# # Sparse graph-attention kernel: per-tile neighbour listing and gathers for the late groups, with the engine schedules reordered to match

A Trainium2 kernel in raw Bass, reviewed for correctness before it was run.

## The reference

~~~python
import numpy as np
import jax
import jax.numpy as jnp
def _softmax(x, axis=-1):
    return jax.nn.softmax(x, axis=axis)
def _gelu(x):
    return jax.nn.gelu(x, approximate=True)
def _silu(x):
    return jax.nn.silu(x)
def _sigmoid(x):
    return jax.nn.sigmoid(x)
def _layernorm(x, axis=-1, eps=1e-5):
    m = jnp.mean(x, axis=axis, keepdims=True)
    v = jnp.var(x, axis=axis, keepdims=True)
    return (x - m) / jnp.sqrt(v + eps)
def _scatter_add(tgt, idx, src, axis=0):
    return tgt.at[idx].add(src)
def _segment_sum(src, seg, n):
    return jax.ops.segment_sum(src, seg, n)
kernel_name = 'mk_adj_preln_d1_adj_256_ce24c2'
def setup_inputs(seed: int = 0):
    np.random.seed(seed)
    _w = jnp.asarray
    def _rec_inputs():
        import jax
        import jax.numpy as jnp
        _gk = jax.random.key(seed)
        x = -0.000929 + 1 * jax.random.normal(jax.random.fold_in(_gk, 1), (8192, 256), jnp.float32)
        _a = jax.random.bernoulli(jax.random.fold_in(_gk, 2), 0.000488281, (8192, 8192))
        adj = _a.astype(jnp.int32)
        return x, adj
    x, adj = _rec_inputs()
    def _L0_gnn_setup():
        import jax, jax.numpy as jnp
        import numpy as np
        N, IN_F, H, D = (4096, 256, 4, 64)
        NEG_SLOPE = 0.2
        key = jax.random.key(seed)
        ks = jax.random.split(key, 8)
        s_w = 1.0 / np.sqrt(H * D)
        s_u = 1.0
        return {'inputs': jax.random.normal(ks[0], (N, IN_F), jnp.float32), 'adj_mat': jax.random.randint(ks[1], (N, N), 0, 2, jnp.int32), 'weight': jax.random.normal(ks[2], (IN_F, H * D), jnp.float32) * s_w, 'weight_u': jax.random.normal(ks[3], (H, D, 1), jnp.float32) * s_u, 'weight_v': jax.random.normal(ks[4], (H, D, 1), jnp.float32) * s_u, 'bias': jax.random.normal(ks[5], (1, H * D), jnp.float32) * s_w, 'proj_w': jax.random.normal(ks[6], (H * D, IN_F), jnp.float32) * (1.0 / np.sqrt(IN_F)), 'proj_b': jax.random.normal(ks[7], (H * D,), jnp.float32) * (1.0 / np.sqrt(IN_F))}
    _L0_gnn_all = _L0_gnn_setup()
    _L0_gnn_in = {k: v for k, v in _L0_gnn_all.items() if k in ('weight', 'weight_u', 'weight_v', 'bias', 'proj_w', 'proj_b', )}
    del _L0_gnn_all
    return {
        "x": x,
        "adj": adj,
        "L0_gnn_weight": _L0_gnn_in["weight"],
        "L0_gnn_weight_u": _L0_gnn_in["weight_u"],
        "L0_gnn_weight_v": _L0_gnn_in["weight_v"],
        "L0_gnn_bias": _L0_gnn_in["bias"],
        "L0_gnn_proj_w": _L0_gnn_in["proj_w"],
        "L0_gnn_proj_b": _L0_gnn_in["proj_b"],
    }
def reference(x, adj, L0_gnn_weight, L0_gnn_weight_u, L0_gnn_weight_v, L0_gnn_bias, L0_gnn_proj_w, L0_gnn_proj_b):
    import jax
    import jax.numpy as jnp
    def _L0_gnn_ref(inputs, adj_mat, weight, weight_u, weight_v, bias, proj_w, proj_b):
        import jax, jax.numpy as jnp
        import numpy as np
        N, IN_F, H, D = (4096, 256, 4, 64)
        NEG_SLOPE = 0.2
        support = (inputs @ weight).reshape(-1, H, D).transpose(1, 0, 2)
        f1 = jnp.einsum('hnd,hd->hn', support, weight_u[..., 0])[:, None, :]
        f2 = jnp.einsum('hnd,hd->hn', support, weight_v[..., 0])[:, :, None]
        scores = jax.nn.leaky_relu(f1 + f2, NEG_SLOPE)
        masked = scores * adj_mat.astype(scores.dtype)
        mask = masked != 0
        neg_inf = jnp.asarray(-jnp.inf, masked.dtype)
        m = jnp.max(jnp.where(mask, masked, neg_inf), axis=2, keepdims=True)
        m = jnp.where(jnp.isfinite(m), m, jnp.zeros_like(m))
        e = jnp.where(mask, jnp.exp(masked - m), jnp.zeros_like(masked))
        denom = e.sum(axis=2, keepdims=True)
        attn = jnp.where(denom > 0, e / jnp.where(denom > 0, denom, 1.0), jnp.zeros_like(e))
        out = jnp.einsum('hnm,hmd->hnd', attn, support)
        out = out.transpose(1, 0, 2).reshape(-1, H * D)
        out = out + bias
        out = out + inputs @ proj_w.T + proj_b
        return out
    h = jnp.maximum(_layernorm(x, axis=-1), 0.0)
    x = x + _L0_gnn_ref(h, adj, L0_gnn_weight, L0_gnn_weight_u, L0_gnn_weight_v, L0_gnn_bias, L0_gnn_proj_w, L0_gnn_proj_b)
    return x
_drawn_inputs = setup_inputs
def setup_inputs(seed=0):
    import zlib
    import numpy as np
    out = dict(_drawn_inputs(seed))
    spreads = {}
    factors = {}
    for name, (base, spread) in spreads.items():
        noise = np.random.default_rng([zlib.crc32(name.encode()), seed]).standard_normal(out[name].shape)
        drawn = base * np.exp(spread * noise) if base else spread * noise
        out[name] = jnp.asarray(drawn.astype(out[name].dtype))
    for name, factor in factors.items():
        out[name] = (out[name] * factor).astype(out[name].dtype)
    return out
~~~

## The kernel before

This version passed the check below.

Parts that the change does not touch are left out, as marked.

~~~python
from contextlib import ExitStack
import concourse.bass as bass
from concourse import mybir
ALU = mybir.AluOpType
ACT = mybir.ActivationFunctionType
F32 = mybir.dt.float32
BF16 = mybir.dt.bfloat16
I32 = mybir.dt.int32
U32 = mybir.dt.uint32
AX_X = mybir.AxisListType.X
P = 128
SLOTS = 16
OWN = 5
SPILL = SLOTS - OWN
BLOCKS = OWN + 1
BITS = 8
LOAD = 4
UNITS = 4
HELD = 6
GS = 2
RING = 3
FIRST = 16
LAST = 16383
NEG = -1e30
SLOPE = 0.2
EPS = 1e-5
class Steps:
    def __init__(self, sem):
        self.sem, self.n = sem, 0
    def __call__(self, ins):
        ins.then_inc(self.sem, 1)
        self.n += 1
        return self.n
def gat_kernel(nc, x, adj, weight, weight_u, weight_v, bias, proj_wT, proj_b, out):
    N, D = x.shape
    H, HD = weight_u.shape[0], weight_u.shape[1]
    HF = H * HD
    KC = D // P
    TILES = N // P
    WORDS = N // BITS
    UT = BITS // UNITS
    BANKS = WORDS // 512
    CANDS = 64
    SEG = WORDS // (CANDS // 8)
    ROW = HF + H
    LOADS = TILES // LOAD
    assert 2 * N - 1 == LAST and LOADS == FIRST
    groups = [(t, GS) for t in range(0, TILES, GS)]
    G = len(groups)
    LATE = G - 2
    counts = [2, 1] * (G // 2 - 2) + [2] * 3
    counts += [0] * (G + 2 - len(counts))
    assert sum(counts) == TILES - FIRST and counts[LATE] == GS and counts[LATE + 1] == 0
    picks = [list(range(FIRST + sum(counts[:g]), FIRST + sum(counts[:g + 1]))) for g in range(G + 2)]
    for g in range(1, G - 1):
        assert FIRST + sum(counts[:g]) >= groups[g][0] + groups[g][1]
    AHEAD = [g for g in range(1, LATE) if FIRST + sum(counts[:g - 1]) >= groups[g][0] + GS]
    gathers = [sum(BLOCKS * groups[q][1] for q in range(g % RING, g + 1, RING)) for g in range(G)]
    R_OFF, R_ROW, R_F2, R_F1 = SLOTS, SLOTS + 1, SLOTS + 2, SLOTS + 2 + H
    REC = R_F1 + H
    SENT = R_F1 - OWN
    E_OFF, E_ROW, E_F2 = R_OFF - OWN, R_ROW - OWN, R_F2 - OWN
    with ExitStack() as ctx:
        def sb(name, shape, dt=F32):
            return ctx.enter_context(nc.sbuf_tensor(name, shape, dt))
        def ps(name, shape):
            return ctx.enter_context(nc.psum_tensor(name, shape, F32))
        def sem(name):
            return ctx.enter_context(nc.semaphore(name))
        table = nc.dram_tensor("support_table", (N, ROW), F32, kind="Internal").ap()
        adj_raw = sb("adj_raw", [P, HELD, UT, WORDS], I32)
        base = sb("base", [P, TILES, HF])
        record = sb("record", [P, TILES, REC])
        seg_top = sb("seg_top", [P, CANDS // 8])
        spilled = sb("spilled", [P, TILES], BF16)
        spare = sb("spare", [P, 4, HF])
        WIDE = RING * GS * BLOCKS * ROW
        att = sb("att", [P, WIDE])
        gathered = att[:, :].rearrange("p (r b k c) -> p r b k c", r=RING, b=GS, k=BLOCKS)
        XN = 2 * LOAD * D
        x_in = att[:, 0:XN].rearrange("p (b i d) -> p b i d", b=2, i=LOAD)
        xhat = att[:, XN:2 * XN].rearrange("p (b i d) -> p b i d", b=2, i=LOAD)
        SN = 2 * 2 * LOAD * ROW
        stage = att[:, 2 * XN:2 * XN + SN].rearrange("p (b h i c) -> p b h i c", b=2, h=2, i=LOAD)
        assert 2 * XN + SN <= WIDE
        uv_tmp = spare[:].rearrange("p (q c) d -> p q c d", q=2)
        ident = sb("ident", [P, P])
# ... lines 88 to 121 left out
        held = sb("held", [P, GS, SPILL])
        slot_pen = sb("slot_pen", [P, RING, GS, SPILL])
        mid = sb("mid", [P, GS])
        reach = sb("reach", [P, GS])
        distance = sb("distance", [P, GS, P])
        onehot = sb("onehot", [P, 2, GS, P])
        onehotT = sb("onehotT", [P, RING, GS, P])
        edge_rec = sb("edge_rec", [P, 2, GS, SENT])
        edge_slot = sb("edge_slot", [P, GS])
        slot_hot = sb("slot_hot", [P, 2, GS, SPILL])
        slot_nbr = sb("slot_nbr", [P, GS, SPILL])
        edge_nbr = sb("edge_nbr", [P, GS])
        idx = sb("idx", [P, RING, GS, BLOCKS], U32)
        score = sb("score", [P, GS, BLOCKS, H])
        void = sb("void", [P, GS, BLOCKS, H])
# ... lines 137 to 251 left out
        POOL_CONSTS = 18
        W_LOADS = 2 * KC + 4
# ... lines 254 to 309 left out
        def _(pe):
# ... lines 311 to 327 left out
            def pack_places(t):
                if buffer_of(t) == 1 and t == FIRST + 1:
                    pe.wait_ge(s_staged, TILES)
                elif t > 0:
                    pe.wait_ge(s_words_seen, t if t <= FIRST else t - 1)
                for k in range(BANKS):
                    nc.tensor.matmul(ps_words[buffer_of(t)][:, k * 512:(k + 1) * 512], ones_row[:],
                                     place[:, k * 512:(k + 1) * 512], start=True, stop=False)
            def pack_unit(t, u):
                n = UNITS * t + u
                pe.wait_ge(s_adj_in[n % HELD], 16 * (n // HELD + 1))
                for s in range(UT):
                    for k in range(BANKS):
                        mm = nc.tensor.matmul(ps_words[buffer_of(t)][:, k * 512:(k + 1) * 512],
                                              pack_w[:, u * UT + s, :], adj_low[:, n % HELD, s, k * 512:(k + 1) * 512],
                                              start=False, stop=(u == UNITS - 1 and s == UT - 1))
                mm.then_inc(s_adj_used, 1)
            pe.wait_ge(s_pool_const, POOL_CONSTS)
            pe.wait_ge(s_dve_const, 9)
            pack_places(0)
            for u in range(UNITS):
                pack_unit(0, u)
            pe.wait_ge(s_w_in, 16 * W_LOADS)
            pe.wait_ge(s_uv, 2 * KC)
            for g in range(LOADS):
                for q in range(LOAD + 1):
# ... lines 354 to 359 left out
                    if q > 0:
                        pack_unit(g + 1, q - 1)
            def offsets(g):
                first, size = groups[g]
                pe.wait_ge(s_spilled, g + 1)
                if g > 0:
# ... lines 366 to 369 left out
            def edge_records(g):
                first, size = groups[g]
                pe.wait_ge(s_onehot, g + 1)
                pe.wait_ge(s_filed, g + 1)
                for b in range(size):
                    mm = nc.tensor.matmul(ps_rec[:, b], onehot[:, g % 2, b], record[:, first + b, OWN:R_F1],
                                          start=True, stop=True)
                mm.then_inc(s_rec, 1)
            def row_scores(g):
                pe.wait_ge(s_score, g + 1)
                for b in range(groups[g][1]):
                    mm = nc.tensor.matmul(ps_row[:, b].rearrange("p k h -> p (k h)"), onehotT[:, g % RING, b],
                                          score_slot[:, b].rearrange("p k h -> p (k h)"), start=True, stop=True)
                mm.then_inc(s_row, 1)
            def edge_refs(g):
                pe.wait_ge(s_ref, g + 1)
                for b in range(groups[g][1]):
                    mm = nc.tensor.matmul(ps_ref[:, b], onehot[:, g % 2, b], row_ref[:, b], start=True, stop=True)
                mm.then_inc(s_refe, 1)
            def aggregate(g, b):
                if g > 0:
                    last, n = groups[g - 1]
                    pe.wait_ge(s_out, last + min(b, n - 1) + 1)
                pe.wait_ge(s_weighted, groups[g][0] + b + 1)
                for k in range(BLOCKS):
                    mm = nc.tensor.matmul(ps_agg[:, b, 0:ROW], ident[:] if k < OWN else onehotT[:, g % RING, b],
                                          gathered[:, g % RING, b, k], start=(k == 0), stop=(k == BLOCKS - 1))
                mm.then_inc(s_agg, 1)
            pe.wait_ge(s_staged, TILES)
            pack_places(FIRST + 1)
            for u in range(UNITS):
                pack_unit(FIRST + 1, u)
            for g in range(LATE):
                if g not in AHEAD:
                    offsets(g)
                if g in AHEAD:
                    edge_records(g)
                if g >= 2:
                    aggregate(g - 2, 0)
                if g not in AHEAD:
                    edge_records(g)
                if g > 0:
                    row_scores(g - 1)
                if g >= 2:
                    aggregate(g - 2, 1)
                if g > 0:
                    edge_refs(g - 1)
                if g + 1 in AHEAD:
                    offsets(g + 1)
                for t in picks[g]:
                    if t + 2 < TILES - 1:
                        pack_places(t + 2)
                        for u in range(UNITS):
                            pack_unit(t + 2, u)
            offsets(LATE)
            pack_places(TILES - 1)
            for u in range(UNITS // 2):
                pack_unit(TILES - 1, u)
            aggregate(LATE - 2, 0)
            edge_records(LATE)
            row_scores(LATE - 1)
            aggregate(LATE - 2, 1)
            for u in range(UNITS // 2, UNITS - 1):
                pack_unit(TILES - 1, u)
            edge_refs(LATE - 1)
            pack_unit(TILES - 1, UNITS - 1)
            offsets(LATE + 1)
            aggregate(LATE - 1, 0)
            edge_records(LATE + 1)
            row_scores(LATE)
            aggregate(LATE - 1, 1)
            edge_refs(LATE)
            aggregate(LATE, 0)
            row_scores(LATE + 1)
            edge_refs(LATE + 1)
            aggregate(LATE, 1)
            aggregate(LATE + 1, 0)
            pe.wait_ge(s_check, 1)
            nc.tensor.matmul(ps_list[0:1, 0:1], missed[:, 2:3], ones_f[:], start=True, stop=True)
            nc.tensor.matmul(ps_list[0:1, 64:64 + TILES], ones_b[:], spilled[:], start=True,
                             stop=True).then_inc(s_missed, 1)
            aggregate(LATE + 1, 1)
            pe.wait_ge(s_flag, 1)
            with pe.If(pe.value_load(flag[0:1, 0:1], min_val=0, max_val=1) > 0):
                def spread_f1(n):
                    pe.wait_ge(d_diag, n + 1)
                    nc.tensor.matmul(ps_f1, dn_ones, dn_diag, start=True, stop=True).then_inc(d_f1, 1)
                with pe.Fori(0, TILES) as i:
                    pe.wait_ge(d_base, 6 * i + 4)
                    for c in range(KC):
                        mm = nc.tensor.transpose(ps_list[:, c * P:(c + 1) * P], dn_xhat[:, c * P:(c + 1) * P], ident[:])
                    mm.then_inc(d_xT, 1)
                    pe.wait_ge(d_hT, i + 1)
                    for c in range(KC):
                        mm = nc.tensor.matmul(ps_agg[:, 1, 0:HF], hT[:, 0, c * P:(c + 1) * P], w_all[:, c, 0, 0:HF],
                                              start=(c == 0), stop=(c == KC - 1))
                    mm.then_inc(d_proj, 1)
                    with pe.Fori(0, TILES) as c:
                        spread_f1(2 * TILES * i + c)
                    with pe.Fori(0, TILES) as c:
# ... lines 470 to 481 left out
        def _(act):
# ... lines 483 to 497 left out
            for g in range(LOADS):
                for q in range(LOAD + 1):
                    if q < LOAD:
                        transposed(LOAD * g + q)
                    if q == 1 and g >= 2:
                        act.wait_ge(s_based, LOAD * (g - 1))
                        act.wait_ge(s_rows_out[g % 2], 16 * (g // 2))
                    if q > 0:
                        staged(LOAD * g + q - 1)
                    if q == 2 and g + 1 < LOADS:
                        deviation(g + 1)
                act.wait_ge(s_staged, LOAD * (g + 1))
                act.dma_start(table_v[g], stage[:, g % 2, 1].rearrange("p i c -> p (i c)")).then_inc(s_rows_out[g % 2], 16)
            def clear(g, at=0, size=GS):
                if g >= RING:
                    act.wait_ge(s_agg, groups[g - RING][0] + at + size)
                nc.scalar.activation(gathered[:, g % RING, at:at + size, :, HF:],
                                     row_no[:, 0:size * BLOCKS * H].rearrange("p (b k h) -> p b k h", b=size, k=BLOCKS),
                                     ACT.Copy, scale=0.0, bias=NEG).then_inc(s_cleared, 1)
            def distances(g):
                first, size = groups[g]
                act.wait_ge(s_spilled, g + 1)
                if g > 0:
                    act.wait_ge(s_onehot, g)
                nc.scalar.activation(reach[:, 0:size], spilled[:, first:first + size], ACT.Square, scale=0.5)
                nc.scalar.activation(slot_pen[:, g % RING, 0:size], held[:, 0:size], ACT.Copy, scale=-NEG,
                                     bias=NEG).then_inc(s_slot_pen, 1)
                act.wait_ge(s_offset, g + 1)
# ... lines 526 to 533 left out
            def record_edges(g):
                size = groups[g][1]
                act.wait_ge(s_rec, g + 1)
                if g >= 2:
                    act.wait_ge(s_score, g - 1)
                nc.scalar.activation(edge_rec[:, g % 2, 0:size], ps_rec[:, 0:size], ACT.Copy).then_inc(s_rec_sb, 1)
            def exponential(g):
                size = groups[g][1]
                act.wait_ge(s_shifted, g + 1)
                for b in range(size):
                    last = nc.scalar.activation(gathered[:, g % RING, b, :, HF:], shifted[:, b], ACT.Exp)
                last.then_inc(s_exp, 1)
            distances(0)
            for g in range(LATE):
                record_edges(g)
                if g == 0:
                    for b in range(2):
                        act.wait_ge(s_rows_out[b], 16 * (LOADS // 2))
                    act.wait_ge(s_xhat, TILES)
                    act.wait_ge(s_xT, TILES)
                    act.wait_ge(s_based, TILES)
                    for q in range(RING):
                        clear(q)
                if g > 0 and g + 1 not in AHEAD:
                    exponential(g - 1)
                if g + 1 >= RING:
                    clear(g + 1)
                distances(g + 1)
                if g > 0 and g + 1 in AHEAD:
                    exponential(g - 1)
            clear(LATE + 1, 0, 1)
            record_edges(LATE)
            exponential(LATE - 1)
            clear(LATE + 1, 1, 1)
            distances(LATE + 1)
            record_edges(LATE + 1)
            exponential(LATE)
            exponential(LATE + 1)
            act.wait_ge(s_flag, 1)
            with act.If(act.value_load(flag[0:1, 0:1], min_val=0, max_val=1) > 0):
                with act.Fori(0, TILES) as i:
                    act.wait_ge(d_base, 6 * i + 2)
                    nc.scalar.activation(std[:, 0:1], mean_var[:, 0, 1:2], ACT.Sqrt,
                                         bias=eps_col[:, 0:1]).then_inc(d_std, 1)
                    act.wait_ge(d_xT, i + 1)
                    nc.scalar.activation(hT[:, 0, :], ps_list[:, 0:KC * P], ACT.Relu).then_inc(d_hT, 1)
                    with act.Fori(0, TILES) as c:
                        n = TILES * i + c
# ... lines 582 to 586 left out
        def _(pool):
# ... lines 588 to 611 left out
            const(pool.tensor_tensor(bias_row[:], bias_row[:], projb_row[:], ALU.add))
            assert const.n == POOL_CONSTS
            pool.wait_ge(s_pool_const, POOL_CONSTS)
            for t in range(TILES):
                g, q = t // LOAD, t % LOAD
                if q == 0:
                    pool.wait_ge(s_x_in[g % 2], 16 * (g // 2 + 1))
                pool.tensor_tensor(base[:, t], x_in[:, g % 2, q, :], bias_row[:], ALU.add).then_inc(s_basev, 1)
                pool.wait_ge(s_staged, t + 1)
                pool.tensor_copy(record[:, t, R_F2:].rearrange("p (a h) -> p a h", a=2), stage[:, g % 2, :, q, HF:])
                pool.wait_ge(s_basev, t + 1)
                pool.tensor_tensor(base[:, t], base[:, t], stage[:, g % 2, 0, q, 0:HF], ALU.add).then_inc(s_based, 1)
            for b in range(2):
                pool.wait_ge(s_rows_out[b], 16 * (LOADS // 2))
            def gather(g, b, k):
                pool.indirect_dma_start(gathered[:, g % RING, b, k, :], None, table,
                                        bass.IndirectOffsetOnAxis(idx[:, g % RING, b, k:k + 1], 0),
                                        bounds_check=N - 1, oob_is_err=False).then_inc(s_gather[g % RING], 16)
            def gather_own(g):
                pool.wait_ge(s_idx_own, g + 1)
                pool.wait_ge(s_cleared, g + 1)
                for b in range(groups[g][1]):
                    for k in range(OWN):
                        gather(g, b, k)
            def gather_spill(g):
                pool.wait_ge(s_idx_spill, g + 1)
                for b in range(groups[g][1]):
                    gather(g, b, OWN)
            for g in range(G - 1):
                gather_own(g)
                gather_spill(g)
            for b in range(GS):
                pool.wait_ge(s_idx_own, G + b)
                pool.wait_ge(s_cleared, G + b)
                for k in range(OWN):
                    gather(G - 1, b, k)
            gather_spill(G - 1)
        @block.vector
        def _(dve):
            v = nc.vector
            step = Steps(s_dve)
            const = Steps(s_dve_const)
            def after(n):
                dve.wait_ge(s_dve, n)
            const(v.memset(eps_col[:], EPS))
            const(v.memset(ones_f[:], 1.0))
            const(v.memset(ones_b[:], 1.0))
            const(v.memset(ones_row[:], 1.0))
            const(v.memset(bit_one[:], 1))
            const(v.memset(seg_top[:], 0.0))
            dve.wait_ge(s_pool_const, 11)
            dve.wait_ge(s_dve_const, 6)
            v.tensor_tensor(bit_mask[:], bit_one[:], bit_ramp[:], ALU.logical_shift_left)
            for s in range(BITS):
# ... lines 666 to 680 left out
            const(v.tensor_copy(missed[:, 3:4], ones_f[:]))
            assert const.n == 9
            def pick_words(t, at):
                ps = ps_words[buffer_of(t)]
                dve.wait_ge(s_adj_used, UNITS * (t + 1))
                for s in range(CANDS // 8):
                    last = v.max(cand[:, s * 8:(s + 1) * 8], ps[:, s * SEG:(s + 1) * SEG])
                last.then_inc(s_words_seen, 1)
                dve.wait_ge(s_words_seen, t + 1)
                v.tensor_tensor(seg_top[:], seg_top[:], cand[:, 7::8], ALU.max)
                after(step(v.max(words[:, at, 0:8], cand[:])))
                after(step(v.match_replace(cand_rest[:], words[:, at, 0:8], cand[:], 0.0)))
                return step(v.max(words[:, at, 8:16], cand_rest[:]))
            def split_words(first, size, n):
                k = size * SLOTS
                after(n)
# ... lines 697 to 706 left out
                for b in range(size):
                    t = first + b
                    after(step(v.max(record[:, t, 0:8], codes[:, b])))
                    after(step(v.match_replace(codes_rest[:], record[:, t, 0:8], codes[:, b], 0.0)))
                    n = step(v.max(record[:, t, 8:16], codes_rest[:]))
                return n
            for g in range(LOADS):
                dve.wait_ge(s_x_in[g % 2], 16 * (g // 2 + 1))
# ... lines 715 to 730 left out
                picked = split_words(g, 1, pick_words(g, 0))
            def list_own(g, at=0, size=GS):
                first = groups[g][0] + at
                mine = slice(at, at + size)
                after(picked)
                if g > 0:
                    dve.wait_ge(s_slot_pen, g)
                nbr = record[:, first:first + size, 0:SLOTS]
                n = step(v.tensor_single_scalar(held[:, mine], nbr[:, :, OWN:], 0.0, ALU.is_gt))
                if g >= RING:
                    dve.wait_ge(s_gather[g % RING], 16 * gathers[g - RING])
                v.tensor_scalar(idx[:, g % RING, mine, 0:OWN], nbr[:, :, 0:OWN], -1.0, float(LAST), ALU.mult,
                                ALU.add).then_inc(s_idx_own, 1)
                after(n)
                with nc.allow_low_precision(reason="counts up to 11 are exact"):
                    n = v.tensor_reduce(spilled[:, first:first + size], held[:, mine], AX_X, ALU.add)
                if at + size == GS:
                    n.then_inc(s_spilled, 1)
            def one_hot(g):
                size = groups[g][1]
                dve.wait_ge(s_distance, g + 1)
                for b in range(size):
                    last = v.tensor_scalar(onehot[:, g % 2, b], distance[:, b], reach[:, b:b + 1], None, ALU.is_lt)
                last.then_inc(s_onehot, 1)
            def list_spill(g):
                size = groups[g][1]
                rec = edge_rec[:, g % 2, 0:size]
                hot = slot_hot[:, g % 2, 0:size]
# ... lines 759 to 765 left out
                after(step(v.tensor_reduce(edge_nbr[:, 0:size], slot_nbr[:, 0:size], AX_X, ALU.add)))
                v.tensor_scalar(idx[:, g % RING, 0:size, OWN], edge_nbr[:, 0:size], -1.0, float(LAST), ALU.mult,
                                ALU.add).then_inc(s_idx_spill, 1)
                for b in range(size):
                    v.tensor_scalar(onehotT[:, g % RING, b], row_no[:], rec[:, b, E_ROW:E_ROW + 1], None, ALU.is_equal)
            def scores(g):
                first, size = groups[g]
                rows = gathered[:, g % RING, 0:size]
                sc, vd = score[:, 0:size], void[:, 0:size]
                dve.wait_ge(s_gather[g % RING], 16 * gathers[g])
                f2 = record[:, first:first + size, R_F2:R_F1]
                v.tensor_tensor(sc[:, :, 0:OWN], rows[:, :, 0:OWN, HF:],
                                f2.unsqueeze(2).to_broadcast([P, size, OWN, H]), ALU.add)
                after(step(v.tensor_tensor(sc[:, :, OWN], rows[:, :, OWN, HF:],
                                           edge_rec[:, g % 2, 0:size, E_F2:], ALU.add)))
                flat = sc.rearrange("p b k h -> p (b k h)")
                after(step(v.scalar_tensor_tensor(flat, flat, SLOPE, flat, ALU.mult, ALU.max)))
                vflat = vd.rearrange("p b k h -> p (b k h)")
                after(step(v.tensor_single_scalar(vflat, flat, 0.0, ALU.is_equal)))
                own = row_score[:, 0:size, 0:OWN].rearrange("p b k h -> p b (k h)")
                v.scalar_tensor_tensor(own, vd[:, :, 0:OWN].rearrange("p b k h -> p b (k h)"), NEG,
                                       sc[:, :, 0:OWN].rearrange("p b k h -> p b (k h)"), ALU.mult, ALU.add)
                after(step(v.scalar_tensor_tensor(sc[:, :, OWN], vd[:, :, OWN], NEG, sc[:, :, OWN], ALU.mult,
                                                  ALU.add)))
                v.tensor_tensor(score_slot[:, 0:size],
                                slot_hot[:, g % 2, 0:size].unsqueeze(3).to_broadcast([P, size, SPILL, H]),
                                sc[:, :, OWN].unsqueeze(2).to_broadcast([P, size, SPILL, H]),
                                ALU.mult).then_inc(s_score, 1)
            def row_maximum(g):
                size = groups[g][1]
                dve.wait_ge(s_row, g + 1)
                dve.wait_ge(s_slot_pen, g + 1)
                after(step(v.tensor_tensor(row_score[:, 0:size, OWN:], ps_row[:, 0:size],
                                           slot_pen[:, g % RING, 0:size].unsqueeze(3).to_broadcast(
                                               [P, size, SPILL, H]), ALU.add)))
                after(step(v.tensor_reduce(row_max[:, 0:size], row_score[:, 0:size].rearrange("p b k h -> p b h k"),
                                           AX_X, ALU.max)))
                flat = row_max[:, 0:size].rearrange("p b h -> p (b h)")
                v.scalar_tensor_tensor(row_ref[:, 0:size].rearrange("p b h -> p (b h)"), flat, 0.1 * NEG, flat,
                                       ALU.is_gt, ALU.mult).then_inc(s_ref, 1)
            def shift(g):
                size = groups[g][1]
                dve.wait_ge(s_ref, g + 1)
                if g > 0:
                    dve.wait_ge(s_exp, g)
                v.tensor_tensor(shifted[:, 0:size, 0:OWN], row_score[:, 0:size, 0:OWN],
                                row_ref[:, 0:size].unsqueeze(2).to_broadcast([P, size, OWN, H]), ALU.subtract)
                dve.wait_ge(s_refe, g + 1)
                v.tensor_tensor(shifted[:, 0:size, OWN], score[:, 0:size, OWN], ps_ref[:, 0:size],
                                ALU.subtract).then_inc(s_shifted, 1)
            def weigh(g):
                dve.wait_ge(s_exp, g + 1)
                for b in range(groups[g][1]):
                    rows = gathered[:, g % RING, b]
                    r = rows[:, :, 0:HF].rearrange("p k (h d) -> p k h d", h=H)
                    v.tensor_tensor(r, r, rows[:, :, HF:].unsqueeze(3).to_broadcast([P, BLOCKS, H, HD]),
                                    ALU.mult).then_inc(s_weighted, 1)
            def output(g, b):
                t = groups[g][0] + b
                dve.wait_ge(s_agg, t + 1)
                after(step(v.tensor_single_scalar(denom[:, b], ps_agg[:, b, HF:ROW], 0.5, ALU.max)))
                after(step(v.reciprocal(rdenom[:, b], denom[:, b])))
                for h in range(H):
                    cols = slice(h * HD, (h + 1) * HD)
                    last = v.scalar_tensor_tensor(base[:, t, cols], ps_agg[:, b, cols], rdenom[:, b, h:h + 1],
                                                  base[:, t, cols], ALU.mult, ALU.add)
                last.then_inc(s_out, 1)
            list_own(0)
            for g in range(LATE):
                if g in AHEAD:
                    one_hot(g)
                n = pick_words(picks[g][0], 0)
                if g == 0:
                    dve.wait_ge(s_based, TILES)
                if g in AHEAD:
                    list_spill(g)
                else:
                    one_hot(g)
                if g > 0:
                    scores(g - 1)
                if g not in AHEAD:
                    list_spill(g)
                if g + 1 in AHEAD:
                    list_own(g + 1)
                if g > 0:
                    row_maximum(g - 1)
                if g >= 2:
                    output(g - 2, 0)
                for t in picks[g][1:]:
                    n = pick_words(t, 1)
                if g > 0:
                    shift(g - 1)
                picked = split_words(picks[g][0], len(picks[g]), n)
                if g + 1 not in AHEAD:
                    list_own(g + 1)
                if g >= 2:
                    output(g - 2, 1)
                if g > 0:
                    weigh(g - 1)
            picked = split_words(TILES - 2, 1, pick_words(TILES - 2, 0))
            list_own(LATE + 1, 0, 1)
            one_hot(LATE)
            scores(LATE - 1)
            list_spill(LATE)
            row_maximum(LATE - 1)
            output(LATE - 2, 0)
            shift(LATE - 1)
            output(LATE - 2, 1)
            picked = split_words(TILES - 1, 1, pick_words(TILES - 1, 0))
            list_own(LATE + 1, 1, 1)
            weigh(LATE - 1)
            one_hot(LATE + 1)
            scores(LATE)
            list_spill(LATE + 1)
            row_maximum(LATE)
            output(LATE - 1, 0)
            shift(LATE)
            output(LATE - 1, 1)
            weigh(LATE)
            scores(LATE + 1)
            output(LATE, 0)
            row_maximum(LATE + 1)
            v.tensor_reduce(missed[:, 0:1], record[:, :, SLOTS - 1], AX_X, ALU.max)
            after(step(v.tensor_reduce(missed[:, 1:2], seg_top[:], AX_X, ALU.max)))
            after(step(v.tensor_single_scalar(missed[:, 1:2], missed[:, 1:2], float(WORDS), ALU.is_ge)))
            v.tensor_tensor(missed[:, 2:3], missed[:, 1:2], missed[:, 0:1], ALU.add).then_inc(s_check, 1)
            shift(LATE + 1)
            weigh(LATE + 1)
            output(LATE, 1)
            output(LATE + 1, 0)
            output(LATE + 1, 1)
            dve.wait_ge(s_missed, 1)
            v.tensor_single_scalar(verdict[:, 0:1], ps_list[0:1, 0:1], 0.0, ALU.not_equal)
            after(step(v.tensor_reduce(verdict[:, 1:2], ps_list[0:1, 64:64 + TILES], AX_X, ALU.max)))
            after(step(v.tensor_single_scalar(verdict[:, 2:3], verdict[:, 1:2], float(P), ALU.is_gt)))
            v.tensor_tensor(flag[:], verdict[:, 0:1], verdict[:, 2:3], ALU.max).then_inc(s_flag, 1)
            dve.wait_ge(s_flag, 1)
            with dve.If(dve.value_load(flag[0:1, 0:1], min_val=0, max_val=1) > 0):
                LINKS = [8, 8]
                def dense_scores(i, c, second, link):
                    n = 2 * TILES * i + TILES * second + c
                    v.tensor_copy(dn_adjf, dn_adjp[:, bass.ds(c * P, P)])
                    v.tensor_tensor(dn_diag, ident[:].unsqueeze(1).to_broadcast([P, H, P]),
                                    record[:, bass.ds(c, 1), R_F1:].rearrange("p o h -> p h o").to_broadcast([P, H, P]),
                                    ALU.mult).then_inc(d_diag, 1)
                    dve.wait_ge(d_f1, n + 1)
                    link(v.tensor_tensor(dn_s, ps_f1, record[:, bass.ds(i, 1), R_F2:R_F1].rearrange(
                        "p o h -> p h o").to_broadcast([P, H, P]), ALU.add))
                    link(v.scalar_tensor_tensor(dn_s, dn_s, SLOPE, dn_s, ALU.mult, ALU.max))
                    link(v.tensor_tensor(dn_s, dn_s, dn_adjf.unsqueeze(1).to_broadcast([P, H, P]), ALU.mult))
                    link(v.tensor_scalar(dn_zero, dn_s, 0.0, NEG, ALU.is_equal, ALU.mult))
                    link(v.tensor_tensor(dn_s, dn_s, dn_zero, ALU.add))
                def chain(at, second):
                    n = [0]
                    def link(ins):
                        n[0] += 1
                        ins.then_inc(d_chain[second], 1)
                        dve.wait_ge(d_chain[second], LINKS[second] * at + n[0])
                    return n, link
                with dve.Fori(0, TILES) as i:
                    v.memset(dn_acc, 0.0).then_inc(d_tail, 1)
# ... lines 927 to 953 left out
                    with dve.Fori(0, TILES) as c:
                        n, link = chain(TILES * i + c, 0)
                        dense_scores(i, c, 0, link)
                        link(v.tensor_reduce(dn_part, dn_s, AX_X, ALU.max))
                        link(v.tensor_tensor(dn_max, dn_max, dn_part, ALU.max))
                        link(v.scalar_tensor_tensor(dn_ref, dn_max, 0.1 * NEG, dn_max, ALU.is_gt, ALU.mult))
                        assert n[0] == LINKS[0]
                    with dve.Fori(0, TILES) as c:
                        at = TILES * i + c
# ... lines 963 to 970 left out
                        link(v.tensor_tensor(dn_acc, dn_acc, ps_agg[:, 0, 0:HF], ALU.add))
                        assert n[0] == LINKS[1]
                        dve.sem_inc(d_acc)
                    v.tensor_single_scalar(dn_den, dn_den, 0.5, ALU.max).then_inc(d_tail, 1)
                    dve.wait_ge(d_tail, 8 * i + 6)
                    v.reciprocal(dn_rden, dn_den).then_inc(d_tail, 1)
# ... lines 977 to 982 left out
def kernel(x, adj, L0_gnn_weight, L0_gnn_weight_u, L0_gnn_weight_v, L0_gnn_bias, L0_gnn_proj_w, L0_gnn_proj_b):
# ... lines 984 to 992 left out
    for name, a in given.items():
        a = _np.ascontiguousarray(a)
        arrays[f"in_{name}"] = a
        args.append(nc.dram_tensor(f"in_{name}", a.shape, _mybir.dt.from_np(a.dtype), kind="ExternalInput").ap())
    out = nc.dram_tensor("out", tuple(x.shape), F32, kind="ExternalOutput").ap()
# ... lines 998 to 1001 left out
~~~

## The change

The change shortens the last part of the pipeline, where a group's neighbour lists are ready only just before they are needed. From group `SOLO` on, each of a group's two tiles is listed, cleared and gathered on its own, so that Pool can start five gathers as soon as one tile is known; `listed(g, b)` gives the semaphore count for each half. The spill gathers of a group move between the two halves of the next one. TensorE, ScalarE and VectorE are reordered to fit, `weigh` is split per tile in the tail, and the overflow check moves behind the last weighting.

~~~diff
--- before.py
+++ after.py
@@ -53,9 +53,13 @@
     assert sum(counts) == TILES - FIRST and counts[LATE] == GS and counts[LATE + 1] == 0
     picks = [list(range(FIRST + sum(counts[:g]), FIRST + sum(counts[:g + 1]))) for g in range(G + 2)]
     for g in range(1, G - 1):
         assert FIRST + sum(counts[:g]) >= groups[g][0] + groups[g][1]
-    AHEAD = [g for g in range(1, LATE) if FIRST + sum(counts[:g - 1]) >= groups[g][0] + GS]
+    AHEAD = [g for g in range(G) if FIRST + sum(counts[:max(g - 1, 0)]) >= groups[g][0] + GS]
+    SOLO = len(AHEAD)
+    assert AHEAD == list(range(SOLO)) and RING <= SOLO < LATE
+    def listed(g, b):
+        return g + 1 if g < SOLO else SOLO + GS * (g - SOLO) + b + 1
     gathers = [sum(BLOCKS * groups[q][1] for q in range(g % RING, g + 1, RING)) for g in range(G)]
     R_OFF, R_ROW, R_F2, R_F1 = SLOTS, SLOTS + 1, SLOTS + 2, SLOTS + 2 + H
     REC = R_F1 + H
     SENT = R_F1 - OWN
@@ -398,42 +402,40 @@
             pe.wait_ge(s_staged, TILES)
             pack_places(FIRST + 1)
             for u in range(UNITS):
                 pack_unit(FIRST + 1, u)
+            offsets(0)
             for g in range(LATE):
-                if g not in AHEAD:
+                if g >= SOLO:
                     offsets(g)
-                if g in AHEAD:
+                else:
                     edge_records(g)
-                if g >= 2:
-                    aggregate(g - 2, 0)
-                if g not in AHEAD:
+                for b in range(GS):
+                    if g >= 2:
+                        aggregate(g - 2, b)
+                if g >= SOLO:
                     edge_records(g)
                 if g > 0:
                     row_scores(g - 1)
-                if g >= 2:
-                    aggregate(g - 2, 1)
-                if g > 0:
                     edge_refs(g - 1)
-                if g + 1 in AHEAD:
+                if g + 1 < SOLO:
                     offsets(g + 1)
                 for t in picks[g]:
                     if t + 2 < TILES - 1:
                         pack_places(t + 2)
                         for u in range(UNITS):
                             pack_unit(t + 2, u)
             offsets(LATE)
+            aggregate(LATE - 2, 0)
             pack_places(TILES - 1)
             for u in range(UNITS // 2):
                 pack_unit(TILES - 1, u)
-            aggregate(LATE - 2, 0)
             edge_records(LATE)
             row_scores(LATE - 1)
+            edge_refs(LATE - 1)
+            for u in range(UNITS // 2, UNITS):
+                pack_unit(TILES - 1, u)
             aggregate(LATE - 2, 1)
-            for u in range(UNITS // 2, UNITS - 1):
-                pack_unit(TILES - 1, u)
-            edge_refs(LATE - 1)
-            pack_unit(TILES - 1, UNITS - 1)
             offsets(LATE + 1)
             aggregate(LATE - 1, 0)
             edge_records(LATE + 1)
             row_scores(LATE)
@@ -443,13 +445,13 @@
             row_scores(LATE + 1)
             edge_refs(LATE + 1)
             aggregate(LATE, 1)
             aggregate(LATE + 1, 0)
+            aggregate(LATE + 1, 1)
             pe.wait_ge(s_check, 1)
             nc.tensor.matmul(ps_list[0:1, 0:1], missed[:, 2:3], ones_f[:], start=True, stop=True)
             nc.tensor.matmul(ps_list[0:1, 64:64 + TILES], ones_b[:], spilled[:], start=True,
                              stop=True).then_inc(s_missed, 1)
-            aggregate(LATE + 1, 1)
             pe.wait_ge(s_flag, 1)
             with pe.If(pe.value_load(flag[0:1, 0:1], min_val=0, max_val=1) > 0):
                 def spread_f1(n):
                     pe.wait_ge(d_diag, n + 1)
@@ -553,15 +555,19 @@
                     act.wait_ge(s_xT, TILES)
                     act.wait_ge(s_based, TILES)
                     for q in range(RING):
                         clear(q)
-                if g > 0 and g + 1 not in AHEAD:
+                if g + 1 >= SOLO:
+                    for b in range(GS):
+                        clear(g + 1, b, 1)
+                elif g + 1 >= RING:
+                    clear(g + 1)
+                if g + 1 < SOLO:
+                    distances(g + 1)
+                if g > 0:
                     exponential(g - 1)
-                if g + 1 >= RING:
-                    clear(g + 1)
-                distances(g + 1)
-                if g > 0 and g + 1 in AHEAD:
-                    exponential(g - 1)
+                if g + 1 >= SOLO:
+                    distances(g + 1)
             clear(LATE + 1, 0, 1)
             record_edges(LATE)
             exponential(LATE - 1)
             clear(LATE + 1, 1, 1)
@@ -626,26 +632,26 @@
             def gather(g, b, k):
                 pool.indirect_dma_start(gathered[:, g % RING, b, k, :], None, table,
                                         bass.IndirectOffsetOnAxis(idx[:, g % RING, b, k:k + 1], 0),
                                         bounds_check=N - 1, oob_is_err=False).then_inc(s_gather[g % RING], 16)
-            def gather_own(g):
-                pool.wait_ge(s_idx_own, g + 1)
-                pool.wait_ge(s_cleared, g + 1)
-                for b in range(groups[g][1]):
+            def gather_own(g, *only):
+                for b in only or range(groups[g][1]):
+                    pool.wait_ge(s_idx_own, listed(g, b))
+                    pool.wait_ge(s_cleared, listed(g, b))
                     for k in range(OWN):
                         gather(g, b, k)
             def gather_spill(g):
                 pool.wait_ge(s_idx_spill, g + 1)
                 for b in range(groups[g][1]):
                     gather(g, b, OWN)
-            for g in range(G - 1):
+            for g in range(SOLO):
                 gather_own(g)
-                gather_spill(g)
-            for b in range(GS):
-                pool.wait_ge(s_idx_own, G + b)
-                pool.wait_ge(s_cleared, G + b)
-                for k in range(OWN):
-                    gather(G - 1, b, k)
+                if g + 1 < SOLO:
+                    gather_spill(g)
+            for g in range(SOLO, G):
+                gather_own(g, 0)
+                gather_spill(g - 1)
+                gather_own(g, 1)
             gather_spill(G - 1)
         @block.vector
         def _(dve):
             v = nc.vector
@@ -812,11 +818,11 @@
                                 row_ref[:, 0:size].unsqueeze(2).to_broadcast([P, size, OWN, H]), ALU.subtract)
                 dve.wait_ge(s_refe, g + 1)
                 v.tensor_tensor(shifted[:, 0:size, OWN], score[:, 0:size, OWN], ps_ref[:, 0:size],
                                 ALU.subtract).then_inc(s_shifted, 1)
-            def weigh(g):
+            def weigh(g, *only):
                 dve.wait_ge(s_exp, g + 1)
-                for b in range(groups[g][1]):
+                for b in only or range(groups[g][1]):
                     rows = gathered[:, g % RING, b]
                     r = rows[:, :, 0:HF].rearrange("p k (h d) -> p k h d", h=H)
                     v.tensor_tensor(r, r, rows[:, :, HF:].unsqueeze(3).to_broadcast([P, BLOCKS, H, HD]),
                                     ALU.mult).then_inc(s_weighted, 1)
@@ -831,34 +837,44 @@
                                                   base[:, t, cols], ALU.mult, ALU.add)
                 last.then_inc(s_out, 1)
             list_own(0)
             for g in range(LATE):
-                if g in AHEAD:
+                due = [t for t in picks[g] if g + 1 >= SOLO and t < groups[g + 2][0]]
+                if 0 < g < SOLO:
                     one_hot(g)
                 n = pick_words(picks[g][0], 0)
+                if due:
+                    picked = split_words(due[0], 1, n)
+                    list_own(g + 1, due[0] % GS, 1)
                 if g == 0:
                     dve.wait_ge(s_based, TILES)
-                if g in AHEAD:
+                if g == 0 or g >= SOLO:
+                    one_hot(g)
+                else:
                     list_spill(g)
-                else:
-                    one_hot(g)
                 if g > 0:
                     scores(g - 1)
-                if g not in AHEAD:
+                if g == 0 or g >= SOLO:
                     list_spill(g)
-                if g + 1 in AHEAD:
+                if g + 1 < SOLO:
                     list_own(g + 1)
-                if g > 0:
-                    row_maximum(g - 1)
+                elif groups[g + 1][0] < picks[g][0]:
+                    list_own(g + 1, 0, 1)
                 if g >= 2:
                     output(g - 2, 0)
+                if g > 0:
+                    row_maximum(g - 1)
                 for t in picks[g][1:]:
-                    n = pick_words(t, 1)
+                    n = pick_words(t, 0 if due else 1)
                 if g > 0:
                     shift(g - 1)
-                picked = split_words(picks[g][0], len(picks[g]), n)
-                if g + 1 not in AHEAD:
-                    list_own(g + 1)
+                if due:
+                    for t in picks[g][1:]:
+                        picked = split_words(t, 1, n)
+                        if t in due:
+                            list_own(g + 1, t % GS, 1)
+                else:
+                    picked = split_words(picks[g][0], len(picks[g]), n)
                 if g >= 2:
                     output(g - 2, 1)
                 if g > 0:
                     weigh(g - 1)
@@ -869,30 +885,32 @@
             list_spill(LATE)
             row_maximum(LATE - 1)
             output(LATE - 2, 0)
             shift(LATE - 1)
-            output(LATE - 2, 1)
+            weigh(LATE - 1, 0)
             picked = split_words(TILES - 1, 1, pick_words(TILES - 1, 0))
             list_own(LATE + 1, 1, 1)
-            weigh(LATE - 1)
+            weigh(LATE - 1, 1)
             one_hot(LATE + 1)
+            output(LATE - 2, 1)
             scores(LATE)
             list_spill(LATE + 1)
             row_maximum(LATE)
             output(LATE - 1, 0)
             shift(LATE)
+            weigh(LATE, 0)
             output(LATE - 1, 1)
-            weigh(LATE)
+            weigh(LATE, 1)
             scores(LATE + 1)
             output(LATE, 0)
             row_maximum(LATE + 1)
+            shift(LATE + 1)
+            weigh(LATE + 1)
+            output(LATE, 1)
             v.tensor_reduce(missed[:, 0:1], record[:, :, SLOTS - 1], AX_X, ALU.max)
             after(step(v.tensor_reduce(missed[:, 1:2], seg_top[:], AX_X, ALU.max)))
             after(step(v.tensor_single_scalar(missed[:, 1:2], missed[:, 1:2], float(WORDS), ALU.is_ge)))
             v.tensor_tensor(missed[:, 2:3], missed[:, 1:2], missed[:, 0:1], ALU.add).then_inc(s_check, 1)
-            shift(LATE + 1)
-            weigh(LATE + 1)
-            output(LATE, 1)
             output(LATE + 1, 0)
             output(LATE + 1, 1)
             dve.wait_ge(s_missed, 1)
             v.tensor_single_scalar(verdict[:, 0:1], ps_list[0:1, 0:1], 0.0, ALU.not_equal)
~~~

## The check

The check is the build for the chip, then a run in the instruction-level simulator with its race detector on. The run must end, and the outputs must be finite and agree with the reference within bounds. The ways it can end:

A. it passes
B. a data race: two accesses to the same memory (SBUF, PSUM or DRAM) that nothing orders, a PSUM bank conflict among them
C. a semaphore race: a wait that different increments can meet, or an increment or clear that is not ordered with a wait and can change what the wait sees
D. deadlock or hang: instructions wait on each other for ever, whether the build finds the cycle, the simulator stops, or the run times out
E. NaN or inf turns up in an output or on the way
F. wrong values: finite, but they differ from the reference by more than the check allows
G. a read of memory that was never written or still holds another tile's data, or an access out of bounds
H. the build refuses the kernel: no space, an operand or instruction that the hardware rules do not allow, or a check of the builder such as low-precision accumulation
I. the chip stops the program with an error

## The review, before the run

**Constants.** TILES = 64, G = 32 and LATE = 30. `counts` is 2,1 repeated fourteen times, then 2,2,2. The first pick of trip g is 16 + 1.5g for even g and 16 + 1.5(g-1) + 2 for odd g. Hence picks[25] = [54], picks[26] = [55, 56], picks[27] = [57], picks[28] = [58, 59] and picks[29] = [60, 61]. The `AHEAD` test holds for g = 0..26, so SOLO = 27 and both asserts pass. `groups[g + 2]` is evaluated only for g ≥ 26 and reaches 31 at most.

**s_idx_own and idx (least trust).** Groups 0..26 give 27 increments. `listed(27, 0)` is 28 and `listed(27, 1)` is 29, so the first listing of group 27 must be b = 0.

Trip 26 on VectorE has `due = [55]`, because 55 < 56. `list_own(g + 1, due[0] % GS, 1)` is therefore `list_own(27, 1, 1)`, which writes `idx[:, 0, 1, 0:OWN]` and raises the count to 28. After `list_spill(26)` and `scores(25)`, the branch `elif groups[g + 1][0] < picks[g][0]` (54 < 55) runs `list_own(27, 0, 1)`. That writes `idx[:, 0, 0, 0:OWN]` and raises the count to 29. The halves come in the wrong order.

Pool runs `gather_own(27, 0)`: `pool.wait_ge(s_idx_own, listed(g, b))` passes at 28, and five indirect DMAs read `idx[:, 0, 0, k]`. Nothing orders those reads after the b = 0 write.
- `s_cleared >= 28` needs only `clear(27, 0, 1)`. That waits for `s_agg >= 49`, from `aggregate(24, 0)`, which depends on `weigh(24)` in trip 25.
- The write's own wait, `s_gather[0] >= 16 * gathers[24]`, covers the old readers of the ring slot, not these.

The read and the write are unordered in both directions. A read that comes early takes group 24's indices and gathers rows for the wrong tile: finite but wrong.

Group 28 repeats it. Trip 27 has `due = [57]`, so (28, 1) makes the count 30 and (28, 0) makes it 31, while Pool waits for 30 before b = 0. Groups 29 and 30 list b = 0 first and are correct, as is group 31 with 36 and 37.

**s_spilled.** It too is raised by the early b = 1 call, before `spilled[:, 54]` is written. Its readers are saved by other waits. ScalarE reaches `distances(27)` after `exponential(25)`, hence after `shift(25)`. TensorE reaches `offsets(27)` after `edge_refs(25)`, hence after `row_maximum(25)`. Both VectorE steps follow the b = 0 listing. Pool has no such wait.

**s_cleared.** There are 27 whole clears, then two per group in b order. They match `listed`.

**gathered.** Each half is cleared after the aggregation three groups back. Both halves are cleared before `gather_spill(g)`. `gathers` stays at 12 per group, and `scores` waits for the full count of its ring slot.

**Deadlock.**
- `scores(g - 1)` in the late trips needs `gather_spill(g - 1)`, which now follows `gather_own(g, 0)`. That index was listed in the previous trip and its clear needs `aggregate(g - 3, 0)`, so there is no cycle.
- In the tail, `aggregate(29, 0)` needs `weigh(29, 0)` and `output(28, 0)`. `aggregate(30, 0)` needs `output(29, 0)` and `weigh(30, 0)`. `aggregate(31, 1)` needs `output(30, 1)`. All come earlier on VectorE without waiting on that matmul.
- `pack_places(63)` needs 62 tiles seen, which trip 29 provides.

**PSUM.** Each `aggregate` still waits for `s_out` of the previous group's same half. `ps_row`, `ps_ref` and `ps_rec` keep their producer and consumer waits.

**words and onehot.** A second pick into slot 0 follows the first tile's split on the same engine. `one_hot(g + 2)` follows `shift(g)`, which waited for `s_refe`.

**Check and tail.** `missed` is read after `s_check`, and the last split and the last `seg_top` update precede it.

**Numerics and build.** No arithmetic, dtype or shape changes. Every `idx` slot was written by earlier groups, so no unwritten read arises.

Chances: A 5, B 83, C 3, D 2, E 1, F 4, G 1, H 1, I 0.
Forecast: B.

## The result

The version failed with a data race.

~~~text
RaceCondition: Single-core race (core 0)
WRITE(idx) without proper synchronization with prior op READ(idx) that updates rows_gathered0 to 1744, but this WRITE only waited on rows_gathered0 >= 1728.
Prior Instruction I-6663 :  PL DMACopy out=[dt.float32@att_set:[[9360, 128], [1, 260]]] in=[dt.float32@support_table_set:[[260, 8192], [1, 260]], dt.uint32@idx_set:[[36, 128], [1, 1]], R[Pool_val_8191_6661]] queue=qPoolDynamic mode=Copy oob_is_err=False cce_op=AluOpType.bypass single_packet=False ant_dge_precooked=False  update:S[rows_gathered0]+=16
Current Instruction I-10460 : DVE TensorScalarPtr wait:S[rows_gathered0]>=1728 out=[dt.uint32@idx_set:[[36, 128], [1, 5]]] in=[dt.float32@record_set+1404:[[1664, 128], [1, 5]], -1, 16383] op0=AluOpType.mult reverse0=False op1=AluOpType.add reverse1=False apply_transpose=False is_tensor_scalar_addr=False is_scalar_tensor_tensor=False is_tensor_tensor_scan=False negate_second_output=False  update:S[own_indices_ready]++1
~~~

## The repair

A later version passed the same check. Against the failing version:

~~~diff
--- before.py
+++ after.py
@@ -835,36 +835,36 @@
                     cols = slice(h * HD, (h + 1) * HD)
                     last = v.scalar_tensor_tensor(base[:, t, cols], ps_agg[:, b, cols], rdenom[:, b, h:h + 1],
                                                   base[:, t, cols], ALU.mult, ALU.add)
                 last.then_inc(s_out, 1)
             list_own(0)
             for g in range(LATE):
                 due = [t for t in picks[g] if g + 1 >= SOLO and t < groups[g + 2][0]]
                 if 0 < g < SOLO:
                     one_hot(g)
+                if g + 1 >= SOLO and groups[g + 1][0] < picks[g][0]:
+                    list_own(g + 1, 0, 1)
                 n = pick_words(picks[g][0], 0)
                 if due:
                     picked = split_words(due[0], 1, n)
                     list_own(g + 1, due[0] % GS, 1)
                 if g == 0:
                     dve.wait_ge(s_based, TILES)
                 if g == 0 or g >= SOLO:
                     one_hot(g)
                 else:
                     list_spill(g)
                 if g > 0:
                     scores(g - 1)
                 if g == 0 or g >= SOLO:
                     list_spill(g)
                 if g + 1 < SOLO:
                     list_own(g + 1)
-                elif groups[g + 1][0] < picks[g][0]:
-                    list_own(g + 1, 0, 1)
                 if g >= 2:
                     output(g - 2, 0)
                 if g > 0:
                     row_maximum(g - 1)
                 for t in picks[g][1:]:
                     n = pick_words(t, 0 if due else 1)
                 if g > 0:
                     shift(g - 1)
                 if due:
~~~

## Which parts matter

Each of these was run through the same check:

- only the part of the repair at lines 844 to 844 (from `n = pick_words(picks[g][0], 0)`) of the failing version: failed with a data race, as before
- only the part of the repair at lines 860 to 861 (from `elif groups[g + 1][0] < picks[g][0]:`) of the failing version: read memory that it had not written, or went out of bounds ("RuntimeError: Attempt to read data for sbuf tensor spilled (id: 10) accessed memory that's partially uninitialized")

## Why

**The fault.** From group `SOLO` = 27 on, Pool identifies a half by a running count. `listed(g, b)` returns `SOLO + GS * (g - SOLO) + b + 1`, so `listed(27, 0)` is 28 and `listed(27, 1)` is 29. That holds only if VectorE lists b = 0 before b = 1.

In VectorE's trip 26 the order is the other way round.
- picks[26] is [55, 56] and `groups[28][0]` is 56, so `due` is [55].
- `list_own(g + 1, due[0] % GS, 1)` is therefore `list_own(27, 1, 1)`. It runs right after the first pick and its split, and raises `s_idx_own` to 28.
- `list_own(27, 0, 1)` comes only from the branch `elif groups[g + 1][0] < picks[g][0]:` (54 < 55), after `list_spill(26)` and `scores(25)`. It raises the count to 29.

Pool's `pool.wait_ge(s_idx_own, listed(g, b))` for (27, 0) passes at 28, when only the b = 1 half is new. Its five gathers then read `idx[:, 0, 0, 0:OWN]`, which VectorE has yet to write for this group.

**How the message arises.**
- `gathers[24]` is 9 groups times 12 = 108, and 16 × 108 = 1728. That is the wait of `list_own(27, ...)`.
- The next gather on that semaphore is (27, 0, 0), which takes it to 1744. It is the prior instruction, reading one word of `idx` at offset 0.
- The current instruction reads `record_set+1404`. One record is 26 words and 1404 / 26 = 54, so it lists tile 54, the b = 0 half of group 27, into `idx` at offset 0.

The gather had therefore been issued before the write it should have followed. The wait at 1728 covers only the readers up to group 24, so the checker reports the write as unordered against the read.

**The repair.** It has two parts.
- The inserted lines call `list_own(g + 1, 0, 1)` before `pick_words` and before the `due` listing. Now 28 means b = 0 and 29 means b = 1, as `listed` says.
- Removing the `elif` takes away the late second call.

The early call has its data. Tile 54 was split at the end of trip 25, and tile 56, for group 28, at the end of trip 26.

This is a cure. Pool's existing wait now stands for the write it needs, and no check is loosened.

**Both parts are needed.** With the insertion alone, b = 0 is listed twice in trip 26, and the second write meets the same gathers behind the same wait. The run failed with a data race, as before.

With the removal alone, nothing lists tile 54, so column 54 of `spilled` is never written while the b = 1 call still raises `s_spilled`. The run stopped on a partly uninitialised read of `spilled`. `distances(27)` reads that column; the message does not say which reader tripped. No line of the repair is unrelated.

**What is not settled.** Trip 27 has the same inversion by count: (28, 1) raises 30 and (28, 0) raises 31, while Pool waits for 30 before b = 0. The failing run reported group 27 and does not show group 28 separately. Making Pool gather those halves in VectorE's order, with matching counts and clears, might be another cure (not run).

## On a chip

Yes, it would probably do harm: engines are ordered only through semaphores (the Trainium skill, "Trainium Architecture — The Big Picture"), and none holds Pool's gathers back until the b = 0 indices are written. By the code, an early gather uses the indices left by group 24, so tile 54 would collect tile 48's neighbours in the slots gathered early, with finite wrong values and no error. No chip run is shown.

## The review in hindsight

The review was right in letter and in cause. The deciding step was to work out `due` for trip 26 as [55], which turns `list_own(g + 1, due[0] % GS, 1)` into the b = 1 half, and to set that against `listed(27, 0)` = 28 on Pool.

The message bears it out in detail: tile 54, offset 0 of `idx`, a wait at 1728 and a read that takes the count to 1744. The review also noted that the b = 0 write's own wait, `s_gather[0] >= 16 * gathers[24]`, covers only the old readers, which is the wait the tool printed.

Its remark that `s_spilled` is raised before `spilled[:, 54]` is written, with the readers saved by later VectorE steps, fits the run of the removal alone: once the b = 0 listing was gone, `spilled` was what the simulator refused. Its claim about group 28 is sound by count but was not shown by a separate report.

## What to carry to other kernels

When a change splits one unit of work into parts and one running semaphore count stands for each part, write out the producer's real order of increments, trip by trip, against the consumer's formula. A correct total does not help if two increments come in swapped order, because the wait then passes on the wrong part's data. Do this where the parts are produced by different branches of a loop, and evaluate the branch conditions with real numbers at the first trip that uses the split.
